# A change to a kernel

A Trainium2 kernel in raw Bass. Each change is traced through the code before it is run; then its result is given, and at the end why.

## The inputs

From the reference program:

~~~python
kernel_name = 'mk_hybrid_d2_jaxref_r8_0c78fb'
~~~

The reference program's inputs, by name, type and shape:

~~~text
L0_attn_a_x: float32 [4, 512, 128]
L0_attn_a_Wq: float32 [4, 128, 128]
L0_attn_a_Wk: float32 [4, 128, 128]
L0_attn_a_Wv: float32 [4, 128, 128]
L0_attn_a_Wo: float32 [4, 128, 128]
L0_attn_a_bo: float32 [4, 128]
L0_attn_a_ln1_g: float32 [4, 128]
L0_attn_a_ln1_b: float32 [4, 128]
L0_attn_a_W1: float32 [4, 128, 512]
L0_attn_a_b1: float32 [4, 512]
L0_attn_a_W2: float32 [4, 512, 128]
L0_attn_a_b2: float32 [4, 128]
L0_attn_a_ln2_g: float32 [4, 128]
L0_attn_a_ln2_b: float32 [4, 128]
L0_attn_b_w_attn: float32 [128, 384]
L0_attn_b_w_proj: float32 [128, 128]
L0_attn_b_embk: float32 [128, 8]
L0_attn_b_embv: float32 [128, 8]
L0_ffn_Wg: float32 [128, 8]
L0_ffn_bg: float32 [8]
L0_ffn_We: float32 [8, 128, 128]
L0_ffn_be: float32 [8, 128]
L1_attn_a_Wq: float32 [128, 128]
L1_attn_a_bq: float32 [128]
L1_attn_a_Wk: float32 [128, 128]
L1_attn_a_bk: float32 [128]
L1_attn_a_Wv: float32 [128, 128]
L1_attn_a_bv: float32 [128]
L1_attn_a_Wo: float32 [128, 128]
L1_attn_a_bo: float32 [128]
L1_attn_a_rel_k_emb: float32 [257, 8]
L1_attn_a_rel_v_emb: float32 [257, 8]
L1_attn_b_Wq: float32 [128, 128]
L1_attn_b_bq: float32 [128]
L1_attn_b_Wk: float32 [128, 128]
L1_attn_b_bk: float32 [128]
L1_attn_b_Wv: float32 [128, 128]
L1_attn_b_bv: float32 [128]
L1_attn_b_k_kernel: float32 [128, 256]
L1_attn_b_k_D: float32 [128]
L1_attn_b_ssm_kernel: float32 [128, 256]
L1_attn_b_D: float32 [128]
L1_attn_b_Wo: float32 [128, 128]
L1_attn_b_bo: float32 [128]
L1_ffn_wqkv: float32 [2, 128, 1536]
L1_ffn_q_scale: float32 [2, 64]
L1_ffn_k_scale: float32 [2, 64]
L1_ffn_wo: float32 [2, 512, 128]
L1_ffn_ln_g: float32 [2, 128]
L1_ffn_ln_b: float32 [2, 128]
L1_ffn_w1: float32 [2, 128, 682]
L1_ffn_b1: float32 [2, 682]
L1_ffn_w2: float32 [2, 341, 128]
L1_ffn_b2: float32 [2, 128]
~~~

## The kernel

This version passes the check below. Parts that the changes do not touch are left out, as marked.

~~~python
from contextlib import ExitStack
import concourse.bass as bass
from concourse import mybir
F32 = mybir.dt.float32
F32R = mybir.dt.float32r
ALU = mybir.AluOpType
ACT = mybir.ActivationFunctionType
AX = mybir.AxisListType
P = 128
C = 4
T = 512
NT = T // P
BANKS = 8
NEG = -1.0e30
EPS = 1e-5
DEPTH_A, DH_A, LOC, BUCKET = 4, 16, 4, 64
NB_A = T // BUCKET
HID_A = 4 * P
HEADS_R, D_R, QG = 16, 8, 8
GROUPS = T // QG
# ... lines 21 to 25 left out
DEPTH_W, HEADS_W, D_W, WIN = 2, 8, 64, 64
PAIRS = HEADS_W // 2
HID_W, HT_W = 341, 3
TAPS, DFT = 256, 384
FT = DFT // P
# ... lines 31 to 42 left out
WA, WA_W = columns([
    ("q_loc", 128), ("k_loc", 128), ("qkv", 256), ("o", 128), ("w1", HID_A), ("w2", HID_A),
    ("bo", 1), ("g1", 1), ("b1n", 1), ("b1", 4), ("b2", 1), ("g2", 1), ("b2n", 1)])
# ... lines 46 to 61 stand in the diff
        self.affine, self.rotations = affine, rotations
        self.c, self.w, self.i = c, w, i
        self.half, self.which, self.conv = half, which, conv
# ... lines 65 to 70 stand in the diff
LAST_READ = {
    "enter": STREAM,
# ... lines 73 to 82 left out
    "gate_turn": each("gate_turned", C),
    "expert": tuple(("expert_scaled", 16, 2 * (4 * e + 3) + a + 1) for a in range(2) for e in range(2)),
# ... lines 85 to 97 stand in the diff
    "h_project": each("h_projected", 3),
    "h_turn": (("h_turned", 1, 1),),
    "h_forward": each("h_transformed", 2),
# ... lines 101 to 108 stand in the diff
        n = seen.get(kind, 0)
        seen[kind] = n + 1
        lane = more.get("c", 0)
        if kind == "norm_mean":
            lane_norm[lane] += 1
        if kind == "shift":
            lane_shift[lane] += 1
        step = Step(kind, n, state["tile"], load=state["load"] if load is None else load, stream=state["stream"],
                    norm=lane_norm[lane], updated=tuple(lane_stream),
                    shift=lane_shift[lane], affine=seen.get("affine", 0),
# ... lines 119 to 125 stand in the diff
            state["stream"] += 1
            lane_stream[lane] = state["stream"]
        plan.append(step)
        return step
    def weights():
# ... lines 131 to 137 left out
    def stage_a():
        first = dict(src="inner", via="norm", dst="normed", gain=("g1", "b1n"), table=WA)
# ... lines 140 to 142 left out
        for layer in range(DEPTH_A):
            load = state["load"]
# ... lines 145 to 196 left out
        norm(src="outer", via="stream", dst="normed", gain=None, table=None)
# ... lines 198 to 208 left out
        norm(src="outer", via="stream", dst="normed", gain=None, table=None)
# ... lines 210 to 214 left out
    def stage_w():
        of_shifted = dict(src="shifted", via="shift", dst="normed", gain=("g", "b"), table=WW)
        weights()
        if seen.get("shift", 0) == 0:
            add("tables", which=2)
        for c in range(C):
            add("shift", c=c, via="norm")
        for layer in range(DEPTH_W):
# ... lines 223 to 246 stand in the diff
                        add("norm_scale", c=c - 1, **of_shifted)
                add("w_out", c=c)
            add("shift", c=3, via="stream")
            add("w_mlp", c=0)
# ... lines 251 to 269 left out
        norm(src="outer", via="stream", dst="normed", gain=None, table=None)
# ... lines 271 to 283 left out
    norm(src="outer", via="stream", dst="inner", gain=None, table=None)
# ... lines 285 to 289 left out
    norm(src="outer", via="stream", dst="inner", gain=None, table=None)
    stage_w()
    stage_h()
    norm(src="outer", via="stream", dst="inner", gain=None, table=None)
# ... lines 294 to 307 stand in the diff
            return ctx.enter_context(nc.sbuf_tensor(name, shape, dtype))
        sems = {}
        def sem(name):
            if name not in sems:
                sems[name] = ctx.enter_context(nc.semaphore(name))
            return sems[name]
        bank = [ctx.enter_context(nc.psum_tensor(f"bank{b}", [P, T], F32)) for b in range(BANKS)]
        tile_full = sem("tile_full")
        outer = sb("outer", [P, C, T])
        inner = sb("inner", [P, C, T])
# ... lines 318 to 320 left out
        shifted = sb("shifted", [P, C, T])
        const = sb("const", [P, CONST_W])
        slots = [sb(f"slot{s}", [P, SLOT]) for s in range(2)]
        table = sb("table", [P, 8192])
# ... lines 325 to 332 left out
        def carve(*shape):
            size = 1
            for s in shape:
                size *= s
            a = place[0][:, cursor[0]:cursor[0] + size]
            cursor[0] += size
            assert cursor[0] <= place[1], cursor[0]
            if len(shape) == 1:
                return a
            names = "abcd"[:len(shape)]
            return a.rearrange(f"p ({' '.join(names)}) -> p {' '.join(names)}",
                               **{n: s for n, s in zip(names[1:], shape[1:])})
# ... lines 345 to 351 left out
        TA = carve(2, 2, T)
# ... lines 353 to 372 left out
        VR = carve(C, NT, P + 2 * QG * D_R)
        PR, PTR = carve(2, T), carve(2, T)
        O2M, W2, TZ, ZR = carve(2, 64), carve(2, 8), carve(2, P), carve(2, P)
        NBR, RSR, RIR = carve(4), carve(8), carve(8)
# ... lines 377 to 383 left out
        position_heads = shifted
        key_table = table[:, 0:ET_W]
        value_table = table[:, 1024:1024 + EV_W * D_R]
        value_blocks = value_table.rearrange("p (b x) -> p b x", x=P * D_R)
# ... lines 388 to 397 stand in the diff
        GW = work[:, PAIRS * T + 2 * HT_W * T:PAIRS * T + 4 * HT_W * T].rearrange("p (a b c) -> p a b c", a=2, b=HT_W)
        SQW = centered
        RNW = squared
        rotary = table[:, 6144:8192].rearrange("p (a t) -> p a t", a=4)
# ... lines 402 to 415 left out
        ident = k_("ident")
        eps_col = k_("eps")
        def wt(step, table_, name, lo=0, width=None):
            a, w = table_[name]
            s = slots[step.load % 2]
            return s[:, a + lo:a + lo + (w if width is None else width)]
        def bc(ap, shape):
            return ap.broadcast_to(shape)
        def exact_(name):
            a, w = CONST[name]
            return exact[:, a - CONST["repeat"][0]:a - CONST["repeat"][0] + w]
# ... lines 427 to 433 stand in the diff
                eng.wait_ge(sem("shift_done"), C * s.shift + c + 1)
            elif s.via == "norm":
                eng.wait_ge(sem("norm_done"), C * (s.norm - (s.kind == "norm_mean")) + c + 1)
            else:
                eng.wait_ge(sem("stream_done"), s.updated[c])
        def reached(eng, name, count):
            if not isinstance(count, int) or count > 0:
                eng.wait_ge(sem(name), count)
        def score_columns(which, g, nk):
            return nk * P if which or g < 2 else (nk - 1) * P + (g + 1) * QG
        def core_steps(eng, which):
            start, before = C * GROUPS * which, None
            for per, rounds, place, nk in segments(which):
# ... lines 447 to 465 left out
                before = lambda back, group=group, rounds=rounds, per=per: group(rounds - 1, per + back)
# ... lines 467 to 475 left out
        def _(sp):
# ... lines 477 to 480 left out
            def tables(s):
                if s.which < 2:
# ... lines 483 to 486 left out
                    rows = ins["embk"][w].shape[1]
                    lo = T - rows if w == 0 else T - 1 - P
                    sp.dma_start(ET8[0:D_R, lo:lo + rows], ins["embk"][w]).then_inc(sem("embk_loaded"), 16)
                    padded = scratch[w]
                    embv = ins["embv"][w]
                    first = lo
                    sp.dma_start(padded[0:first, :], bc(embv[0:1, :], [first, D_R])).then_inc(sem("embv_padded"), 16)
                    sp.dma_start(padded[first:first + rows, :], embv).then_inc(sem("embv_padded"), 16)
# ... lines 495 to 497 left out
                    sp.wait_ge(sem("embk_widened"), 2 * w + 2)
                    for j in range(2 * QG):
                        shift = QG - 1 - j % QG
                        sp.dma_start(key_table[D_R * j:D_R * j + D_R, :], ET8[0:D_R, shift:shift + ET_W])\
                            .then_inc(sem("key_table"), 16)
                    sp.wait_ge(sem("embv_padded"), 48 * (w + 1))
                    sp.dma_start(value_table, bass.AP(padded.tensor, 0, [[D_R, P], [1, EV_W * D_R]]))\
                        .then_inc(sem("value_table"), 16)
                else:
                    sp.wait_ge(sem("r_head_copied"), 2 * CHUNKS)
                    sp.dma_start(table[:, 6144:8192], ins["rotary"]).then_inc(sem("rotary_loaded"), 16)
                    sp.dma_start(table[:, 0:6144], ins["dft"]).then_inc(sem("dft_loaded"), 16)
            def weights(s):
                if s.load >= 2:
# ... lines 512 to 517 stand in the diff
            def leave(s):
                sp.wait_ge(sem("token_out_done"), s.n + 1)
                sp.dma_start(out[s.c].rearrange("(a p) f -> p a f", p=P), token_out[:, s.c])\
# ... lines 521 to 535 stand in the diff
                return pe.matmul(o, l, r, start=start, stop=stop)
            def enter(s):
# ... lines 538 to 542 left out
            def leave(s):
                pe.wait_ge(sem("stream_done"), s.stream - C + s.c + 1)
# ... lines 545 to 548 left out
            def norm_mean(s):
                source_ready(pe, s, s.c)
                mm(take(s.k)[:, :], k_("mean"), streams[s.src][:, s.c, :]).then_inc(tile_full, 1)
# ... lines 552 to 565 left out
            def a_context(s):
# ... lines 567 to 574 left out
                for u in range(1, NB_A):
                    dst = o[0:64, (u - 1) * 65:u * 65]
# ... lines 577 to 582 left out
            def a_scores(s):
                b = s.c % 2
                pe.wait_ge(sem("a_local_copied"), 2 * (s.n // NT + 1))
                lo = 0 if s.w else P
# ... lines 587 to 635 left out
            def gate(s):
                o = take(s.k)
                for c in range(C):
                    pe.wait_ge(sem("norm_done"), C * s.norm + c + 1)
                    for a in range(NT):
                        dst = o[:, (c * NT + a) * 8:(c * NT + a + 1) * 8]
# ... lines 642 to 664 left out
            def r_project(s):
# ... lines 666 to 669 left out
                o = take(s.k + 2)
                for a in range(NT):
# ... lines 672 to 678 stand in the diff
                pe.wait_ge(sem("r_values_copied"), C * (s.which + 1))
# ... lines 680 to 703 left out
                def spread(G, g, Q, at, nk):
                    if g % 4 == 0:
# ... lines 706 to 709 left out
                        for half in range(2):
                            to = QG * D_R * (1 - half)
# ... lines 712 to 746 left out
            def r_out(s):
# ... lines 748 to 751 left out
                    last = mm(o, wt(s, WR, "o"), position_heads[:, s.c, :], start=False)
# ... lines 753 to 761 stand in the diff
            def w_value(s):
# ... lines 763 to 801 stand in the diff
                last.then_inc(tile_full, 1)
            def w_mlp(s):
                pe.wait_ge(sem("norm_done"), C * s.norm + s.c + 1)
                for j in range(HT_W):
                    mm(take(s.k + 2 * j)[:, :], wt(s, WW, "w1g", j * P, P), normed[:, s.c, :]).then_inc(tile_full, 1)
                    mm(take(s.k + 2 * j + 1)[:, :], wt(s, WW, "w1a", j * P, P), normed[:, s.c, :]).then_inc(tile_full, 1)
                o = take(s.k + 2 * HT_W)
                for j in range(HT_W):
                    pe.wait_ge(sem("w_gated"), HT_W * s.n + j + 1)
                    last = mm(o[:, :], wt(s, WW, "w2", j * P, P), HW[:, s.n % 2, j, :], start=(j == 0), stop=(j == HT_W - 1))
                last.then_inc(tile_full, 1)
            def h_kernels(s):
# ... lines 814 to 841 left out
            def h_forward(s):
# ... lines 843 to 851 left out
            def h_inverse(s):
# ... lines 853 to 858 left out
            def h_out(s):
                pe.wait_ge(sem("h_gated"), s.c + 1)
                mm(take(s.k)[:, :], wt(s, WH, "o"), VH[:, s.c, :]).then_inc(tile_full, 1)
            parts = dict(weights=lambda s: weights_here(pe, s), enter=enter, leave=leave, norm_mean=norm_mean, norm_scale=norm_scale, a_project=a_project, a_context=a_context,
# ... lines 863 to 869 stand in the diff
                if s.kind in parts:
                    parts[s.kind](s)
        @block.scalar
        def _(act):
            def full(k):
                act.wait_ge(tile_full, k + 1)
                return tile_of(k)
            def copy(dst, src):
                return act.activation(dst, src, ACT.Identity)
# ... lines 879 to 881 left out
            def norm_scale(s):
# ... lines 883 to 885 left out
                act.activation(squared[:, s.c, :], variance, ACT.Exp, scale=-0.5).then_inc(sem("norm_rstd"), 1)
            def a_project(s):
                b = s.c % 2
                copy(QL[:, b, :], full(s.k)[:, :]).then_inc(sem("a_local_copied"), 1)
                copy(KL[:, b, :], full(s.k + 1)[:, :]).then_inc(sem("a_local_copied"), 1)
# ... lines 891 to 894 left out
            def a_scores(s):
                i, lo = s.i % 2, (0 if s.w else P)
# ... lines 897 to 901 left out
            def a_turn(s):
                i = s.i % 2
                src, dst = full(s.k), TA[:, i, 0, :]
# ... lines 905 to 933 left out
            def core(s):
                def turned(G, g, Q, at, nk):
                    act.wait_ge(sem("r_turned"), G + 1)
                    copy(PTR[:, g % 2, 0:nk * P], bank[2 + g % 2][:, 0:nk * P]).then_inc(sem("r_turn_copied"), 1)
                def exps(G, g, Q, at, nk):
                    act.wait_ge(sem("r_max"), G + 1)
                    n = score_columns(s.which, g, nk)
                    act.activation(PR[:, g % 2, 0:n], bank[g % 2][:, 0:n], ACT.Exp, bias=NBR[:, g % 4:g % 4 + 1],
                                   accum_out=RSR[:, g % 8:g % 8 + 1]).then_inc(sem("r_exp"), 1)
                for st in core_steps(act, s.which):
                    st(turned, 8)
                    st(exps, 6)
# ... lines 946 to 952 stand in the diff
                act.activation(tile_of(s.k)[:, :], tile_of(s.k)[:, :], ACT.Ln, bias=eps_col[:, 1:2], scale=2.0 ** 30)\
                    .then_inc(sem("w_log"), 1)
                act.wait_ge(sem("w_log"), s.n + 1)
                if s.n >= 4:
                    act.wait_ge(sem("w_scaled"), s.n - 3)
                act.activation(RNW[:, s.n % 4, :], tile_of(s.k)[:, :], ACT.Exp, bias=eps_col[:, 2:3], scale=-0.5)\
                    .then_inc(sem("w_inverse"), 1)
            def w_value(s):
                for a in range(NT):
                    copy(VW[:, a, :], full(s.k + a)[:, :]).then_inc(sem("w_v_copied"), 1)
            def w_scores(s):
# ... lines 964 to 970 stand in the diff
                if s.n % 2 == 0:
                    return
                act.wait_ge(tile_full, s.k + 1)
                act.wait_ge(sem("w_turned"), s.n)
                v = "p (a b t) -> p a b t"
                lo = 0 if s.i else 1
# ... lines 977 to 984 stand in the diff
                        .then_inc(sem("w_gelu"), 1)
                act.preload_act_table_set("natural_log_exp_and_others")
            def h_kernels(s):
                act.wait_ge(tile_full, s.k + 1)
                copy(KNT[:, :, 0:TAPS], tile_of(s.k)[:, :].rearrange("p (a t) -> p a t", a=2)).then_inc(sem("h_taps"), 1)
                for v in range(2):
                    for part in range(2):
                        copy(SPEC[:, v, part, :], full(s.k + 1 + 2 * v + part)[:, 0:DFT]).then_inc(sem("h_spectra"), 1)
# ... lines 993 to 996 left out
            def h_turn(s):
                copy(KTH[:, s.n % 2, :, :].rearrange("p a t -> p (a t)"), full(s.k)[:, :]).then_inc(sem("h_turned"), 1)
            def h_forward(s):
                for part in range(2):
                    copy(XH[:, s.n % 2, part, :], full(s.k + part)[:, 0:DFT]).then_inc(sem("h_transformed"), 1)
            parts = dict(weights=lambda s: weights_here(act, s), norm_mean=norm_mean, norm_scale=norm_scale, a_project=a_project, a_context=a_context, a_scores=a_scores, a_turn=a_turn,
                         a_out=a_out, a_mlp=a_mlp, gate=gate, gate_turn=gate_turn, r_project=r_project, core=core, w_rotate=w_rotate,
                         w_length=w_length, w_value=w_value, w_scores=w_scores, w_turn=w_turn, w_heads=w_heads,
                         w_mlp=w_mlp, h_kernels=h_kernels, h_project=h_project, h_turn=h_turn, h_forward=h_forward)
# ... lines 1006 to 1011 left out
        def _(dve):
# ... lines 1013 to 1017 left out
            def full(k):
                dve.wait_ge(tile_full, k + 1)
                return tile_of(k)
            def tables(s):
# ... lines 1022 to 1024 left out
                rows = ins["embk"][w].shape[1]
                lo = T - rows if w == 0 else T - 1 - P
# ... lines 1027 to 1031 left out
            def enter(s):
                dve.tensor_copy(outer[:, s.c, :], full(s.k)[:, :]).then_inc(sem("stream_done"), 1)
            def leave(s):
                dve.tensor_copy(token_out[:, s.c].rearrange("p a f -> p (a f)"), full(s.k)[:, :])\
                    .then_inc(sem("token_out_done"), 1)
            def add_residual(s, k, stream, bias=None):
                o = full(k)[:, :]
                if bias is None:
                    step = dve.tensor_tensor(stream[:, s.c, :], o, stream[:, s.c, :], ALU.add)
# ... lines 1041 to 1185 left out
            def core(s):
# ... lines 1187 to 1207 left out
                def weigh(G, g, Q, at, nk):
                    by_value = bank[4 + g % 2][:, QG * D_R * (1 - g % 2):QG * D_R * (1 - g % 2) + P]
                    inverse = RIR[:, g % 8:g % 8 + 1]
# ... lines 1211 to 1219 left out
                def head_copy(G, g, Q, at, nk):
# ... lines 1221 to 1223 left out
                    dst = out_flat[:, bass.ds(at[0] * T + (at[1] - 3) * QG, 4 * QG)]
                    src = bank[7][:, 0:4 * QG]
                    if s.which == 0:
                        dve.tensor_copy(dst, src).then_inc(sem("r_head_copied"), 1)
                    else:
# ... lines 1229 to 1231 left out
                        dve.tensor_scalar(dst, src, wt(s, WR, "bv"), None, ALU.add).then_inc(sem("r_head_copied"), 1)
# ... lines 1233 to 1245 left out
            def r_out(s):
                add_residual(s, s.k, outer, wt(s, WR, "bo") if s.which else None)
            def w_rotate(s):
# ... lines 1249 to 1265 stand in the diff
                    dve.tensor_tensor_reduce(out=SW[:, s.n % 2, a, lo:256], in0=full(s.k + a)[:, lo:256],
                                             in1=k_("window_mask")[:, lo - 64:192], scale=-8.0, scalar=3e38,
                                             op0=ALU.add, op1=ALU.min, accum_out=small_w[:, s.n % 4, a:a + 1])\
                        .then_inc(sem("w_scored"), 1)
            def w_turn(s):
# ... lines 1271 to 1273 left out
                lo = 0 if s.i else 1
                o = full(s.k)
                if s.n:
# ... lines 1277 to 1289 stand in the diff
                for j in range(HT_W):
                    o = full(s.k + 2 * j + 1)[:, :]
                    dve.wait_ge(sem("w_gelu"), HT_W * s.n + j + 1)
                    dve.scalar_tensor_tensor(out=HW[:, s.n % 2, j, :], in0=o, scalar=wt(s, WW, "b1a", j, 1),
                                             in1=GW[:, s.n % 2, j, :], op0=ALU.add, op1=ALU.mult).then_inc(sem("w_gated"), 1)
                add_residual(s, s.k + 2 * HT_W, inner, wt(s, WW, "b2"))
            def h_forward(s):
# ... lines 1297 to 1302 left out
            def h_inverse(s):
                k = KH[:, s.c, :]
                dve.scalar_tensor_tensor(out=k, in0=k, scalar=wt(s, WH, "D" if s.conv else "k_D"), in1=full(s.k)[:, :],
                                         op0=ALU.mult, op1=ALU.add).then_inc(sem("h_convolved"), 1)
                dve.wait_ge(sem("h_convolved"), s.n + 1)
                if s.conv == 0:
                    dve.tensor_tensor(k, k, VH[:, s.c, :], ALU.mult).then_inc(sem("h_kv"), 1)
                else:
                    dve.tensor_tensor(VH[:, s.c, :], k, QH[:, s.c, :], ALU.mult).then_inc(sem("h_gated"), 1)
            def h_out(s):
                add_residual(s, s.k, outer, wt(s, WH, "bo"))
# ... lines 1314 to 1321 stand in the diff
                    parts[s.kind](s)
        @block.gpsimd
        def _(pool):
            half = P // 2
            def norm_scale(s):
                if s.gain:
                    pool.wait_ge(sem("norm_scaled"), s.affine + 1)
                    a = streams[s.dst][:, s.c, :]
                    pool.tensor_scalar(a, a, wt(s, s.table, s.gain[1]), None, ALU.add).then_inc(sem("norm_done"), 1)
                    pool.wait_ge(sem("norm_done"), C * s.norm + s.c + 1)
            def shift(s):
                reached(pool, "w_added", s.rotations)
                source_ready(pool, s, s.c)
                if s.n == 0:
                    pool.memset(shifted[half:P, :, 0:1], 0.0).then_inc(sem("first_cleared"), 1)
                    pool.wait_ge(sem("first_cleared"), 1)
                if s.c == 0 and s.via == "norm":
# ... lines 1339 to 1341 left out
                    pool.memset(PW[:, :, :, 0:WIN], 0.0).then_inc(sem("pad_cleared"), 1)
# ... lines 1343 to 1346 left out
            def core(s):
                def spread(G, g, Q, at, nk):
                    half, first = g % 2, at[1] - g % 4
# ... lines 1350 to 1365 left out
                def embed(G, g, Q, at, nk):
# ... lines 1367 to 1372 left out
                    dst = VR.rearrange("p l b c -> p (l b) c")[:, bass.ds(at[0] * NT, nk), room:room + QG * D_R]
                    src = value_blocks[:, blocks, at_group:at_group + QG * D_R]
                    pool.tensor_tensor(dst, src, bc(k_("ones")[:, 0:QG * D_R].unsqueeze(1), [P, nk, QG * D_R]), ALU.mult)\
                        .then_inc(sem("r_embedded"), 1)
                def own_head(G, g, Q, at, nk):
# ... lines 1378 to 1384 left out
                    pool.tensor_tensor(ZR[:, g % 2, :], TZ[:, g % 2, :], k_("head_mask"), ALU.mult).then_inc(sem("r_masked"), 1)
# ... lines 1386 to 1388 left out
                for st in core_steps(pool, s.which):
                    st(own_head, 9)
# ... lines 1391 to 1398 stand in the diff
                pool.tensor_tensor(YH[:, b, 0, :], M1[:, b, 0, :], M2[:, b, 1, :], ALU.subtract).then_inc(sem("h_product"), 1)
                pool.tensor_tensor(YH[:, b, 1, :], M1[:, b, 1, :], M2[:, b, 0, :], ALU.add).then_inc(sem("h_product"), 1)
            parts = dict(weights=lambda s: weights_here(pool, s), norm_scale=norm_scale, shift=shift, core=core, w_rotate=w_rotate, h_forward=h_forward)
# ... lines 1402 to 1405 left out
def shape_constants():
# ... lines 1407 to 1439 left out
    d = p % D_W
    half_idx = (2 * (d % (D_W // 2))).astype(np.float32)
    inv_freq = (np.float32(1.0) / np.float32(10000.0) ** (half_idx / np.float32(D_W))).astype(np.float32)
    t = np.arange(T, dtype=np.float32)
# ... lines 1444 to 1450 stand in the diff
    turn = np.arange(T)[:, None] * theta[None, :]
    forward = np.concatenate([np.cos(turn), -np.sin(turn)], 1).reshape(NT, P, 2 * DFT).transpose(1, 0, 2)
    inverse = np.concatenate([np.cos(turn).T, -np.sin(turn).T], 0) / DFT
    inverse = inverse.reshape(2 * FT, P, T).transpose(1, 0, 2)
    dft = np.concatenate([forward.reshape(P, -1), inverse.reshape(P, -1)], 1).astype(np.float32)
    return {"const": const, "rotary": rotary, "dft": dft}
def lay_out(inputs):
# ... lines 1458 to 1461 left out
        for key, value in parts.items():
# ... lines 1463 to 1466 left out
    def rows(w):
        tiles = -(-w.shape[0] // P)
        full = np.zeros((tiles * P, w.shape[1]), w.dtype)
        full[:w.shape[0]] = w
        return full.reshape(tiles, P, -1).transpose(1, 0, 2)
# ... lines 1472 to 1490 left out
    B = {k[10:]: v for k, v in inputs.items() if k.startswith("L1_attn_a_")}
    pack("wR1", WR, WR_W, {"q": B["Wq"].T, "k": B["Wk"].T, "v": B["Wv"].T, "o": B["Wo"].T, "bq": column(B["bq"]),
# ... lines 1493 to 1508 stand in the diff
    pack("wH", WH, WH_W, {"q": H["Wq"].T, "k": H["Wk"].T, "v": H["Wv"].T, "o": H["Wo"].T,
                          "kernels": np.concatenate([H["k_kernel"], H["ssm_kernel"]], 1),
# ... lines 1511 to 1533 left out
~~~

## The check

Each version is built for the chip and then run in the instruction-level simulator with its race detector on. The run must end, and the outputs must be finite and agree with the reference within bounds. A version can fail by a data race, a semaphore race, a deadlock, NaN or inf, wrong values, a read of memory that it has not written, or a refusal by the build. The simulator fills memory that was never written with NaN and refuses most reads of bytes that still belong to an earlier tile.

## Change 1, to the kernel above

~~~diff
--- before.py
+++ after.py
@@ -46,16 +46,17 @@
 WE, WE_W = columns([("experts", EXPERTS * P), ("gate", EXPERTS), ("be", P), ("bg", EXPERTS)])
 WR, WR_W = columns([("q", 128), ("k", 128), ("v", 128), ("o", 128), ("bq", 1), ("bk", 1), ("bv", 1), ("bo", 1)])
 WW, WW_W = columns([
-    ("q", 512), ("q_rot", 512), ("k", 512), ("k_rot", 512), ("v", 512), ("o", 512),
+    ("q", 512), ("k", 512), ("v", 512), ("o", 512),
     ("w1a", HT_W * P), ("w1g", HT_W * P), ("w2", HT_W * P),
-    ("qs", 1), ("qs_rot", 1), ("ks", 1), ("ks_rot", 1), ("g", 1), ("b", 1), ("b1a", HT_W), ("b1g", HT_W), ("b2", 1)])
+    ("qs", 1), ("ks", 1), ("g", 1), ("b", 1), ("b1a", HT_W), ("b1g", HT_W), ("b2", 1)])
 WH, WH_W = columns([("q", 128), ("k", 128), ("v", 128), ("o", 128), ("kernels", 2 * TAPS),
                     ("bq", 1), ("bk", 1), ("bv", 1), ("bo", 1), ("k_D", 1), ("D", 1)])
 SLOT = max(WA_W, WE_W, WR_W, WW_W, WH_W)
+SCALE_LAG = 3
 LOADS = ["A0", "A1", "A2", "A3", "E", "R0", "E", "R1", "W0", "W1", "H", "W0", "W1"]
 class Step:
     def __init__(self, kind, n, k, load, stream, norm, updated, shift, affine, rotations, c=0, w=0, i=0, half=0, which=0, conv=0,
-                 x="", pt=0, hp=0, src="", via="", dst="", gain=None, table=None, name=""):
+                 x="", pt=0, hp=0, src="", via="", dst="", gain=None, table=None, name="", u=0, tile=None):
         self.kind, self.n, self.k = kind, n, k
         self.load, self.stream, self.norm, self.shift = load, stream, norm, shift
         self.updated = updated
@@ -65,6 +66,7 @@
         self.x, self.pt, self.hp = x, pt, hp
         self.src, self.via, self.dst = src, via, dst
         self.gain, self.table, self.name = gain, table, name
+        self.u, self.tile = u, tile
 STREAM = (("stream_done", 1, 1),)
 def each(name, per, n=None):
     return tuple((name, per, i + 1) for i in range(n or per))
@@ -85,13 +87,12 @@
     "expert_out": STREAM,
     "r_project": (("r_q_copied", 1, 1), ("r_keys_split", 1, 1), ("r_values_copied", 1, 1)),
     "r_out": STREAM,
-    "w_rotate": (("w_cos", 1, 1), ("w_sin", 1, 1)),
+    "w_rotate": (("w_sin", 1, 1),),
     "w_length": (("w_inverse", 1, 1),),
     "w_value": each("w_v_copied", NT),
     "w_scores": each("w_scored", 2),
     "w_turn": (("w_turned", 1, 1),),
-    "w_values": (("w_normalised", 1, 1),),
-    "w_heads": (("w_heads_copied", 1, 1),),
+    "w_values": (("w_heads_copied", 1, 1),),
     "w_out": STREAM,
     "w_mlp": tuple((x, HT_W, j + 1) for j in range(HT_W) for x in ("w_gelu", "w_gated")) + STREAM,
     "h_kernels": (("h_taps", 1, 1),) + each("h_spectra", 4),
@@ -101,8 +102,12 @@
     "h_inverse": (("h_convolved", 1, 1),),
     "h_out": STREAM,
     "leave": (("token_out_done", 1, 1),)}
+HELD = (6, 7)
+SHORT = (0, 1, 2, 3, 4, 5)
+POOLS = {"w_values": HELD, "w_scores": SHORT, "w_turn": SHORT}
 def make_plan():
     plan, seen, released = [], {}, []
+    banks, before, newest = [], [], [-1] * BANKS
     state = {"tile": 0, "stream": 0, "load": -1}
     lane_norm, lane_shift, lane_stream = [-1] * C, [-1] * C, [0] * C
     def add(kind, load=None, **more):
@@ -119,7 +124,13 @@
                     rotations=seen.get("w_rotate", 0), **more)
         if kind == "norm_scale" and more["gain"]:
             seen["affine"] = seen.get("affine", 0) + 1
+        if kind == "core":
+            step.tile = tuple(newest)
         for name, a, b in LAST_READ.get(kind, ()):
+            b_ = min(POOLS.get(kind, range(BANKS)), key=lambda one: (newest[one], one))
+            banks.append(b_)
+            before.append(newest[b_])
+            newest[b_] = len(released)
             released.append((name, state["stream"] + 1 if name == "stream_done" else a * n + b))
         state["tile"] += len(LAST_READ.get(kind, ()))
         if kind in ("enter", "a_out", "a_mlp", "expert_out", "r_out", "w_out", "w_mlp", "h_out", "fold"):
@@ -223,24 +234,35 @@
             load = state["load"]
             for c in range(C):
                 order = [(x, pt) for pt in range(PAIRS) for x in ("q", "k")]
-                for j in range(len(order) + 1):
+                for j in range(len(order) + SCALE_LAG):
                     if j < len(order):
                         add("w_rotate", c=c, x=order[j][0], pt=order[j][1])
-                    if j:
+                    if 1 <= j <= len(order):
                         add("w_length", c=c, x=order[j - 1][0], pt=order[j - 1][1])
-                if c:
-                    add("shift", c=c - 1, via="stream")
-                add("w_value", c=c)
-                units = [(i, hp) for i in range(NT) for hp in range(PAIRS)]
-                for j in range(len(units) + 4):
+                    if j == len(order):
+                        if c:
+                            add("shift", c=c - 1, via="stream")
+                        add("w_value", c=c)
+                    if j >= SCALE_LAG:
+                        add("w_scale", c=c, x=order[j - SCALE_LAG][0], pt=order[j - SCALE_LAG][1])
+                units = [(i, hp) for hp in range(PAIRS) for i in range(NT)]
+                first = seen.get("w_scores", 0)
+                held = None
+                for j in range(len(units) + 3):
                     if j < len(units):
                         add("w_scores", c=c, i=units[j][0], hp=units[j][1])
                     if 1 <= j <= len(units):
-                        add("w_turn", c=c, i=units[j - 1][0], hp=units[j - 1][1])
+                        add("w_weigh", c=c, i=units[j - 1][0], hp=units[j - 1][1])
                     if 2 <= j <= len(units) + 1:
-                        add("w_values", c=c, i=units[j - 2][0], hp=units[j - 2][1])
-                    if 3 <= j <= len(units) + 2 and units[j - 3][1] == PAIRS - 1:
-                        add("w_heads", c=c, i=units[j - 3][0])
+                        add("w_turn", c=c, i=units[j - 2][0], hp=units[j - 2][1])
+                    if j >= 3:
+                        i, hp = units[j - 3]
+                        if i == 0:
+                            held = add("w_values", c=c, i=i, hp=hp, u=first + j - 3)
+                        else:
+                            add("w_values_on", c=c, i=i, hp=hp, u=first + j - 3, tile=held)
+                        if i == NT - 1:
+                            add("w_heads", c=c, hp=hp, tile=held)
                     if c and j == 3:
                         add("norm_mean", c=c - 1, **of_shifted)
                     if c and j == 9:
@@ -294,14 +316,14 @@
     stage_w()
     for c in range(C):
         add("leave", c=c)
-    return plan, released
+    return plan, released, banks, before
 def segments(which):
     per = GROUPS // NT
     if which == 0:
         return [(per, C, (lambda it, g, b=b: (it, per * b + g)), b + 1) for b in range(NT)]
     return [(per, GROUPS // per, (lambda it, g, c=c: (c, per * it + g, it)), NT) for c in range(C)]
 def hybrid_network(nc, ins, scratch, out):
-    plan, released = make_plan()
+    plan, released, bank_of, tile_before = make_plan()
     ctx = ExitStack()
     with ctx:
         def sb(name, shape, dtype=F32):
@@ -388,10 +410,9 @@
         cursor[0] = 0
         QW, KW = carve(PAIRS, T), carve(PAIRS, T)
         VW = carve(NT, T)
-        R1, R2 = carve(2, T), carve(2, T)
-        SW, PW = carve(2, 2, 256), carve(2, 2, 256)
+        R1, RS, R2 = carve(4, T), carve(4, T), carve(4, T)
+        SW, PW = carve(2, 2, 256), carve(3, 2, 256)
         TW = carve(2, T)
-        OW = carve(2, T)
         AW = carve(PAIRS, T)
         small_w = carve(4, 8)
         HW = work[:, PAIRS * T:PAIRS * T + 2 * HT_W * T].rearrange("p (a b c) -> p a b c", a=2, b=HT_W)
@@ -427,7 +448,7 @@
         def whole_words(ap):
             return ap.bitcast(F32)
         def tile_of(k):
-            return bank[k % BANKS]
+            return bank[bank_of[k]]
         block = ctx.enter_context(nc.Block())
         def source_ready(eng, s, c):
             if s.via == "shift":
@@ -512,6 +533,12 @@
                     sp.wait_ge(sem("stream_done"), stage_ends[s.load - 2])
                 src = ins["w" + s.name]
                 sp.dma_start(slots[s.load % 2][:, 0:src.shape[1]], src).then_inc(sem(f"slot{s.load % 2}_loaded"), 16)
+            def w_rotate(s):
+                sp.wait_ge(sem("w_sin"), s.n + 1)
+                step = D_W // 2
+                for a in range(0, P, step):
+                    to = a ^ step
+                    sp.dma_start(R2[to:to + step, s.n % 4, :], RS[a:a + step, s.n % 4, :]).then_inc(sem("w_swapped"), 16)
             def enter(s):
                 x = ins["x"][s.c].rearrange("(a p) f -> p a f", p=P)
                 sp.dma_start(token_io[:, s.c], x).then_inc(sem(f"x_loaded{s.c}"), 16)
@@ -521,15 +548,20 @@
                     .then_inc(sem("out_written"), 16)
             sp.dma_start(const[:, :], ins["const"]).then_inc(sem("const_loaded"), 16)
             order = [s for s in plan if s.kind == "enter"] + [s for s in plan if s.kind == "weights"][:2]
-            order += [s for s in plan if s.kind in ("weights", "tables", "leave") and s not in order]
+            loads = {s.load: s for s in plan if s.kind == "weights"}
+            for s in plan:
+                if s.kind == "w_rotate" and s.load + 1 in loads and loads[s.load + 1] not in order:
+                    order.append(loads[s.load + 1])
+                if s.kind in ("weights", "tables", "leave", "w_rotate") and s not in order:
+                    order.append(s)
             for s in order:
-                {"tables": tables, "weights": weights, "enter": enter, "leave": leave}[s.kind](s)
+                {"tables": tables, "weights": weights, "enter": enter, "leave": leave, "w_rotate": w_rotate}[s.kind](s)
             sp.wait_ge(sem("out_written"), 16 * C)
         @block.tensor
         def _(pe):
             def take(k):
-                if k >= BANKS:
-                    name, count = released[k - BANKS]
+                if tile_before[k] >= 0:
+                    name, count = released[tile_before[k]]
                     pe.wait_ge(sem(name), count)
                 return tile_of(k)
             def mm(o, l, r, start=True, stop=True):
@@ -672,7 +704,8 @@
                     last = mm(o[:, a * P:(a + 1) * P], y[:, a * P:(a + 1) * P], wt(s, WR, "v"))
                 last.then_inc(tile_full, 1)
             def core(s):
-                for name, count in released[s.k - BANKS:s.k]:
+                for k in s.tile:
+                    name, count = released[k]
                     pe.wait_ge(sem(name), count)
                 pe.wait_ge(sem("r_q_copied"), C * (s.which + 1))
                 pe.wait_ge(sem("r_keys_split"), C * (s.which + 1))
@@ -753,9 +786,7 @@
                 last.then_inc(tile_full, 1)
             def w_rotate(s):
                 pe.wait_ge(sem("shift_done"), C * s.shift + s.c + 1)
-                h = shifted[:, s.c, :]
-                mm(take(s.k)[:, :], wt(s, WW, s.x, s.pt * P, P), h).then_inc(tile_full, 1)
-                mm(take(s.k + 1)[:, :], wt(s, WW, s.x + "_rot", s.pt * P, P), h).then_inc(tile_full, 1)
+                mm(take(s.k)[:, :], wt(s, WW, s.x, s.pt * P, P), shifted[:, s.c, :]).then_inc(tile_full, 1)
             def w_length(s):
                 pe.wait_ge(sem("w_squared"), s.n + 1)
                 mm(take(s.k)[:, :], k_("pair_ones"), SQW[:, s.n % 4, :]).then_inc(tile_full, 1)
@@ -763,39 +794,39 @@
                 for a in range(NT):
                     mm(take(s.k + a)[:, :], shifted[:, s.c, a * P:(a + 1) * P], wt(s, WW, "v")).then_inc(tile_full, 1)
             def w_scores(s):
-                pe.wait_ge(sem("w_scaled"), 8 * (s.n // 16 + 1))
+                pe.wait_ge(sem("w_scaled"), 8 * (s.n // 16) + 2 * s.hp + 2)
                 lo = 0 if s.i else WIN
                 for a in range(2):
                     rows_ = slice(D_W * a, D_W * a + D_W)
                     mm(take(s.k + a)[:, WIN + lo:256], QW[rows_, s.hp, s.i * P:(s.i + 1) * P],
                        KW[rows_, s.hp, s.i * P - WIN + lo:(s.i + 1) * P]).then_inc(tile_full, 1)
             def w_turn(s):
-                pe.wait_ge(sem("w_exp"), s.n + 1)
+                pe.wait_ge(sem("w_weighed"), s.n + 1)
                 o = take(s.k)
                 for a in range(2):
                     for blk in range(0 if s.i else 1, 2):
                         last = pe.transpose(o[:, (2 * a + blk) * P:(2 * a + blk + 1) * P],
-                                            PW[:, s.n % 2, a, blk * P:(blk + 1) * P], ident)
-                last.then_inc(tile_full, 1)
+                                            PW[:, s.n % 3, a, blk * P:(blk + 1) * P], ident)
+                last.then_inc(tile_full, 1)
+            def head_values(s, o):
+                pe.wait_ge(sem("w_turned"), s.u + 1)
+                for blk in range(0 if s.i else 1, 2):
+                    for a in range(2):
+                        h = 2 * s.hp + a
+                        last = mm(o[a * 64:(a + 1) * 64, s.i * P:(s.i + 1) * P], VW[:, s.i - 1 + blk, h * 64:(h + 1) * 64],
+                                  TW[:, s.u % 2, (2 * a + blk) * P:(2 * a + blk + 1) * P],
+                                  start=(blk == (0 if s.i else 1)), stop=(blk == 1))
+                return last
             def w_values(s):
-                if s.i == 0 and s.hp == 0:
-                    pe.wait_ge(sem("w_v_copied"), NT * (s.n // 16 + 1))
-                pe.wait_ge(sem("w_turned"), s.n + 1)
-                o = take(s.k)
-                for a in range(2):
-                    h = 2 * s.hp + a
-                    for blk in range(0 if s.i else 1, 2):
-                        last = mm(o[:, a * 64:(a + 1) * 64], TW[:, s.n % 2, (2 * a + blk) * P:(2 * a + blk + 1) * P],
-                                  VW[:, s.i - 1 + blk, h * 64:(h + 1) * 64], start=(blk == (0 if s.i else 1)), stop=(blk == 1))
-                last.then_inc(tile_full, 1)
-            def w_heads(s):
-                pe.wait_ge(sem("w_normalised"), PAIRS * (s.n + 1))
-                o = take(s.k)
-                for pt in range(PAIRS):
-                    last = pe.transpose(o[:, pt * P:(pt + 1) * P], OW[:, s.i % 2, pt * P:(pt + 1) * P], ident)
-                last.then_inc(tile_full, 1)
+                if s.hp == 0:
+                    pe.wait_ge(sem("w_v_copied"), NT * (s.u // 16 + 1))
+                head_values(s, take(s.k)).then_inc(tile_full, 1)
+            def w_values_on(s):
+                last = head_values(s, tile_of(s.tile.k))
+                if s.i == NT - 1:
+                    last.then_inc(sem("w_valued"), 1)
             def w_out(s):
-                pe.wait_ge(sem("w_heads_copied"), NT * (s.n + 1))
+                pe.wait_ge(sem("w_heads_copied"), PAIRS * (s.n + 1))
                 o = take(s.k)
                 for pt in range(PAIRS):
                     last = mm(o[:, :], wt(s, WW, "o", pt * P, P), AW[:, pt, :], start=(pt == 0), stop=(pt == PAIRS - 1))
@@ -863,7 +894,7 @@
                          a_scores=a_scores, a_turn=a_turn, a_values=a_values, a_out=a_out, a_mlp=a_mlp, gate=gate, gate_turn=gate_turn,
                          expert=expert, expert_out=expert_out, r_project=r_project, core=core, r_out=r_out,
                          w_rotate=w_rotate, w_length=w_length, w_value=w_value, w_scores=w_scores, w_turn=w_turn,
-                         w_values=w_values, w_heads=w_heads, w_out=w_out, w_mlp=w_mlp, h_kernels=h_kernels,
+                         w_values=w_values, w_values_on=w_values_on, w_out=w_out, w_mlp=w_mlp, h_kernels=h_kernels,
                          h_project=h_project, h_turn=h_turn, h_forward=h_forward, h_inverse=h_inverse, h_out=h_out)
             pe.wait_ge(sem("const_loaded"), 16)
             for s in plan:
@@ -946,7 +977,7 @@
             def w_rotate(s):
                 if s.c == 0 and s.pt == 0 and s.x == "q":
                     act.wait_ge(sem("norm_done"), C * (s.norm + 1))
-                act.wait_ge(tile_full, s.k + 1)
+                full(s.k)
                 act.activation(SQW[:, s.n % 4, :], tile_of(s.k)[:, :], ACT.Square).then_inc(sem("w_squared"), 1)
             def w_length(s):
                 act.wait_ge(tile_full, s.k + 1)
@@ -964,7 +995,7 @@
                 lo = 64 if s.i else P
                 for a in range(2):
                     act.wait_ge(sem("w_scored"), 2 * s.n + a + 1)
-                    last = act.activation(PW[:, s.n % 2, a, lo:256], SW[:, s.n % 2, a, lo:256], ACT.Exp, scale=-1.0,
+                    last = act.activation(PW[:, s.n % 3, a, lo:256], SW[:, s.n % 2, a, lo:256], ACT.Exp, scale=-1.0,
                                           bias=small_w[:, s.n % 4, a:a + 1], accum_out=small_w[:, s.n % 4, 2 + a:3 + a])
                 last.then_inc(sem("w_exp"), 1)
             def w_turn(s):
@@ -977,8 +1008,8 @@
                 copy(TW[:, s.n % 2, :].rearrange(v, a=2, b=2)[:, :, lo:2, :], tile_of(s.k)[:, :].rearrange(v, a=2, b=2)[:, :, lo:2, :])\
                     .then_inc(sem("w_turned"), 1)
             def w_heads(s):
-                copy(AW[:, :, s.i * P:(s.i + 1) * P], full(s.k)[:, :].rearrange("p (a t) -> p a t", a=PAIRS))\
-                    .then_inc(sem("w_heads_copied"), 1)
+                act.wait_ge(sem("w_valued"), s.n + 1)
+                copy(AW[:, s.hp, :], tile_of(s.tile.k)[:, :]).then_inc(sem("w_heads_copied"), 1)
             def w_mlp(s):
                 for j in range(HT_W):
                     act.activation(GW[:, s.n % 2, j, :], full(s.k + 2 * j)[:, :], ACT.Gelu, bias=wt(s, WW, "b1g", j, 1))\
@@ -1249,17 +1280,17 @@
                 t = 0 if s.x == "q" else 2
                 if s.n == 0:
                     dve.wait_ge(sem("rotary_loaded"), 16)
-                reached(dve, "w_scaled", s.n - 1)
+                reached(dve, "w_scaled", s.n - 3)
                 dve.wait_ge(sem("w_squared"), s.n + 1)
-                dve.scalar_tensor_tensor(out=R1[:, s.n % 2, :], in0=full(s.k)[:, :], scalar=wt(s, WW, s.x + "s"),
+                dve.scalar_tensor_tensor(out=R1[:, s.n % 4, :], in0=full(s.k)[:, :], scalar=wt(s, WW, s.x + "s"),
                                          in1=rotary[:, t, :], op0=ALU.mult, op1=ALU.mult).then_inc(sem("w_cos"), 1)
-                dve.scalar_tensor_tensor(out=R2[:, s.n % 2, :], in0=full(s.k + 1)[:, :], scalar=wt(s, WW, s.x + "s_rot"),
+                dve.scalar_tensor_tensor(out=RS[:, s.n % 4, :], in0=full(s.k)[:, :], scalar=wt(s, WW, s.x + "s"),
                                          in1=rotary[:, t + 1, :], op0=ALU.mult, op1=ALU.mult).then_inc(sem("w_sin"), 1)
-            def w_length(s):
+            def w_scale(s):
                 dve.wait_ge(sem("w_added"), s.n + 1)
                 dve.wait_ge(sem("w_inverse"), s.n + 1)
                 dve.scalar_tensor_tensor(out=(QW if s.x == "q" else KW)[:, s.pt, :], in0=RNW[:, s.n % 4, :], scalar=1e12,
-                                         in1=R1[:, s.n % 2, :], op0=ALU.min, op1=ALU.mult).then_inc(sem("w_scaled"), 1)
+                                         in1=R1[:, s.n % 4, :], op0=ALU.min, op1=ALU.mult).then_inc(sem("w_scaled"), 1)
             def w_scores(s):
                 lo = 64 if s.i else P
                 for a in range(2):
@@ -1277,13 +1308,15 @@
                     dve.wait_ge(sem("w_turned"), s.n)
                 dve.tensor_copy(TW[:, s.n % 2, :].rearrange(v, a=2, b=2)[:, :, lo:2, :],
                                 o[:, :].rearrange(v, a=2, b=2)[:, :, lo:2, :]).then_inc(sem("w_turned"), 1)
-            def w_values(s):
-                o = full(s.k)
+            def w_weigh(s):
+                lo = 64 if s.i else P
                 inverse = small_w[:, s.n % 4, 4:6]
+                dve.wait_ge(sem("w_exp"), s.n + 1)
                 link(dve.reciprocal(inverse, small_w[:, s.n % 4, 2:4]))
-                dve.tensor_tensor(OW[:, s.i % 2, s.hp * P:(s.hp + 1) * P].rearrange("p (h d) -> p h d", h=2),
-                                  o[:, 0:P].rearrange("p (h d) -> p h d", h=2), bc(inverse.unsqueeze(2), [P, 2, D_W]),
-                                  ALU.mult).then_inc(sem("w_normalised"), 1)
+                for a in range(2):
+                    row = PW[:, s.n % 3, a, lo:256]
+                    last = dve.tensor_scalar(row, row, inverse[:, a:a + 1], None, ALU.mult)
+                last.then_inc(sem("w_weighed"), 1)
             def w_out(s):
                 add_residual(s, s.k, inner)
             def w_mlp(s):
@@ -1314,8 +1347,8 @@
             parts = dict(weights=lambda s: weights_here(dve, s), tables=tables, enter=enter, leave=leave, norm_mean=norm_mean, norm_scale=norm_scale, fold=fold, a_project=a_project,
                          a_linear=a_linear, a_context=a_context, a_scores=a_scores, a_turn=a_turn, a_values=a_values,
                          a_out=a_out, a_mlp=a_mlp, gate=gate, expert=expert, expert_out=expert_out, r_project=r_project,
-                         core=core, r_out=r_out, w_rotate=w_rotate, w_length=w_length, w_scores=w_scores, w_turn=w_turn,
-                         w_values=w_values, w_out=w_out, w_mlp=w_mlp, h_forward=h_forward, h_inverse=h_inverse, h_out=h_out)
+                         core=core, r_out=r_out, w_rotate=w_rotate, w_scale=w_scale, w_scores=w_scores, w_turn=w_turn,
+                         w_weigh=w_weigh, w_out=w_out, w_mlp=w_mlp, h_forward=h_forward, h_inverse=h_inverse, h_out=h_out)
             dve.wait_ge(sem("const_loaded"), 16)
             for s in plan:
                 if s.kind in parts:
@@ -1391,8 +1424,9 @@
                     st(embed, 7)
                     st(spread, 0)
             def w_rotate(s):
-                pool.wait_ge(sem("w_sin"), s.n + 1)
-                pool.tensor_tensor(R1[:, s.n % 2, :], R1[:, s.n % 2, :], R2[:, s.n % 2, :], ALU.add).then_inc(sem("w_added"), 1)
+                pool.wait_ge(sem("w_cos"), s.n + 1)
+                pool.wait_ge(sem("w_swapped"), 64 * (s.n + 1))
+                pool.tensor_tensor(R1[:, s.n % 4, :], R1[:, s.n % 4, :], R2[:, s.n % 4, :], ALU.add).then_inc(sem("w_added"), 1)
             def h_forward(s):
                 b = s.n % 2
                 pool.wait_ge(sem("h_multiplied"), s.n + 1)
@@ -1444,7 +1478,7 @@
     freqs = (t[None, :] * inv_freq[:, None]).astype(np.float32).astype(np.float64)
     base = (half_idx + 0.4 * D_W) / (1.4 * D_W)
     scale = base.astype(np.float64)[:, None] ** ((t - T // 2) / (WIN // 2))[None, :]
-    sign = np.where(d < D_W // 2, -1.0, 1.0)[:, None]
+    sign = np.where(d < D_W // 2, 1.0, -1.0)[:, None]
     cos, sin = np.cos(freqs), np.sin(freqs) * sign
     rotary = np.stack([cos * scale, sin * scale, cos / scale, sin / scale], 1).reshape(P, 4 * T).astype(np.float32)
     theta = np.pi * (np.arange(DFT) + 0.5) / DFT
@@ -1493,16 +1527,13 @@
                            "bk": column(B["bk"]), "bv": column(B["bv"]), "bo": column(B["bo"])})
     W = {k[7:]: v for k, v in inputs.items() if k.startswith("L1_ffn_")}
     inner = HEADS_W * D_W
-    swapped = np.arange(inner).reshape(HEADS_W, 2, D_W // 2)[:, ::-1].reshape(-1)
     for i in range(DEPTH_W):
         q, k, v = (W["wqkv"][i][:, j * inner:(j + 1) * inner] for j in range(3))
         twice = lambda a: column(np.concatenate([a, a]))
-        turned = lambda a: np.concatenate([a[D_W // 2:], a[:D_W // 2]])
         pack(f"wW{i}", WW, WW_W, {
-            "q": q, "q_rot": q[:, swapped], "k": k, "k_rot": k[:, swapped], "v": v, "o": rows(W["wo"][i]),
+            "q": q, "k": k, "v": v, "o": rows(W["wo"][i]),
             "w1a": W["w1"][i][:, :HID_W], "w1g": W["w1"][i][:, HID_W:], "w2": rows(W["w2"][i]),
-            "qs": twice(W["q_scale"][i]), "qs_rot": twice(turned(W["q_scale"][i])),
-            "ks": twice(W["k_scale"][i]), "ks_rot": twice(turned(W["k_scale"][i])),
+            "qs": twice(W["q_scale"][i]), "ks": twice(W["k_scale"][i]),
             "g": column(W["ln_g"][i]), "b": column(W["ln_b"][i]),
             "b1a": column(W["b1"][i][:HID_W]), "b1g": column(W["b1"][i][HID_W:]), "b2": column(W["b2"][i])})
     H = {k[10:]: v for k, v in inputs.items() if k.startswith("L1_attn_b_")}
~~~

### Trace

1. The hunks, in order.
- WW drops `q_rot`, `k_rot`, `qs_rot`, `ks_rot`; `SCALE_LAG = 3`; Step gains `u`, `tile`.
- LAST_READ: `w_rotate` has one tile, and `w_values` is released by `w_heads_copied`.
- `HELD`, `SHORT`, `POOLS`, `banks`, `before`, `newest` choose the PSUM bank of each tile; `core` keeps `tuple(newest)`.
- stage_w order: `w_scale` lags by 3, units run hp-major, and `w_weigh`, `w_values_on`, per-hp `w_heads` appear.
- Carving: R1, RS, R2 have four slots, PW three, OW is gone.
- SP: `w_rotate` issues four DMAs from RS to R2 on `w_swapped`; the order of weight loads changes.
- PE: `take`, `core`, `w_rotate`, `w_scores`, `w_turn`, `head_values`, `w_values_on`, `w_out`.
- ACT: PW index, `w_heads`. DVE: `w_rotate`, `w_scale`, `w_weigh`. Pool: the add waits on `w_cos` and `w_swapped`.
- Constants: the sign flips, packing drops the rotated weights.

2. Rotation values. RS holds q times qs times the signed sine at the source partition, and `to = a ^ step` with step 32 sends 0..31 to 32..63 and back, and likewise for 64..127. Destination d < 32 needs minus q[d+32]·sin, whose source has d >= 32 and now the sign -1. Cosine, sine and scale depend on `d % 32` only, so the source row has the right factor. The values agree.

3. Rotation slots. Step n uses slot n%4. DVE at step 4 has `reached(dve, "w_scaled", s.n - 3)`, so 1: scale 0 is done, hence add 0 and, if its wait is sound, swap 0. R1, RS and R2 slot 0 are then free. In plan order scale n-4 comes at j=n-1, before rotate n, on the same DVE queue, so this wait cannot block itself. RNW slot reuse has `w_scaled` at s.n-3 on ACT, which also matches.

4. Bank choice. Could a default-pool tile take a held bank that is still open, and wait for a `w_heads_copied` that lies later in the plan? The first held tile opens at j=3, just before `norm_mean`, so its bank is the newest and is not picked. At j=9 the tile opened at j=7 has been followed by six SHORT tiles (two scores and one turn at each of j=8 and 9), so its bank may be older than all six; but the other HELD bank is older still, its last tile dating from j=3 or earlier. `norm_scale` takes an older bank, and the open one survives. The next `w_values` picks the older HELD bank, whose release precedes it (the heads of hp=0 come at j=6). No cycle is found.

5. Accumulation in the held bank. For i=0 only blk=1 runs, with start and stop true; for i>0 blk=0 starts both a halves, blk=1 stops them. The two halves lie in different quadrants. A later start clears bits over the bank and quadrant, but earlier column blocks are complete and, as the Trainium skill's PSUM page states, the data stay. ACT reads only after `w_valued`, set by the i=3 matmul. `w_values` count n and `w_heads` count n both run per hp, so release n+1 matches.

6. PW has three slots. Could ACT's exp n overwrite slot n%3 before PE transposes unit n-3? At j=n-1 `w_turn` n-3 runs on DVE if even, on ACT if odd, and reads only after the transposed tile is full. DVE's score n follows that on its queue and ACT waits on `w_scored`. SW reuse is covered by `w_weigh` n-2 at j=n-1, which waits `w_exp` >= n-1. The reuse closes both ways. TW: transpose n at j=n+2 follows values n-2 at j=n+1 on PE, whose matmuls complete in order.

7. QW and KW: `8*(n//16)+2*hp+2` covers q and k of pair hp, since scales run q,k per pair. For unit 0 the value is 2; for the last unit of c=0 it is 8. VW and AW rewrites for the next c follow ACT's waits for `w_valued` and later tiles.

8. Space. R1 through AW now end at 17920 words, 17952 with `small_w`, against 14368 before. The size behind `place[1]` is in left-out lines, while the two slots shrink by 1026 words each. The printed lines do not decide it. GW ends at 8192, so PW's zero pad, at 13312 onwards, stays clear of it.

9. SP order. The load after the current one is placed before the first `w_rotate` of a stage and waits for the end of the stage two loads back, which precedes that rotation's stage. No dependence on a later swap is seen.

10. The swap semaphore. SP runs `sp.wait_ge(sem("w_sin"), s.n + 1)` and issues four DMAs, each `.then_inc(sem("w_swapped"), 16)`. Pool waits `64 * (s.n + 1)`. Can step 1's DMAs be in flight while step 0's are unfinished? DVE does rotate 0, 1, 2 and 3 with `reached` counts -3, -2, -1 and 0, so none of them waits for Pool. `w_sin` reaches 2 with no dependence on `w_swapped`, and SP does not wait on `w_swapped` at all. Thus up to four steps, sixteen DMAs, may count on one semaphore.

11. The consequence. Pool's wait for 64 may be met by, say, 60 from step 0 and 4 from step 1. The Trainium skill's DMA page says that completion is not FIFO per issuing engine, and that two DMAs in flight sharing one semaphore let a wait pass before the first has landed. Steps 0 and 1 use different R2 slots but one semaphore. Does another line close it? `w_cos` orders only DVE, and `w_sin` only the source. By contrast, the `key_table` DMAs share a semaphore, but the printed `slot0/1_loaded` and `x_loaded{c}` are separate names per buffer, and `embv_padded` is waited at its total before SP goes on. No line closes the swap. Midway, step 10 may be issued once scale 6 is done, while swaps 7, 8 and 9 are outstanding, so the situation persists.

12. Weighing. Banks, slots, accumulation and values close on printed lines. The wait in step 10 can be met by different increments on the very first rotations; the stale R2 read it permits is a consequence of the same fault. The forecast is that the race detector reports the semaphore `w_swapped` first; a simulator that took the DMAs of SP's queue as finishing in order would let it pass.

Verdict before the run: it fails with a semaphore race (chance of passing: 23 in 100).

### Result

The version failed with a semaphore race.

~~~text
SemaphoreRace: Pool (I-38187) waits for semaphore $119 w_swapped >= 64, which can be met by SP (I-127) (incremented it to 16), SP (I-128) (incremented it to 32), SP (I-129) (incremented it to 48), SP (I-130) (incremented it to 64) and also by SP (I-132) (incremented it to 80), SP (I-133) (incremented it to 96), SP (I-134) (incremented it to 112), SP (I-135) (incremented it to 128): on hardware the wait may pass after either.
~~~

## Trying a fix

Steps 10 and 11 found this fault: Pool (I-38187) needs w_swapped >= 64 from I-127 to I-130, yet I-132 to I-135, the next rotation's DMAs, count on the same semaphore. Each R2 slot needs its own count. No other printed DMA added by the change shares one.

~~~diff
--- before.py
+++ after.py
@@ -539,5 +539,6 @@
                 for a in range(0, P, step):
                     to = a ^ step
-                    sp.dma_start(R2[to:to + step, s.n % 4, :], RS[a:a + step, s.n % 4, :]).then_inc(sem("w_swapped"), 16)
+                    sp.dma_start(R2[to:to + step, s.n % 4, :], RS[a:a + step, s.n % 4, :])\
+                        .then_inc(sem(f"w_swapped{s.n % 4}"), 16)
             def enter(s):
                 x = ins["x"][s.c].rearrange("(a p) f -> p a f", p=P)
@@ -1426,5 +1427,5 @@
             def w_rotate(s):
                 pool.wait_ge(sem("w_cos"), s.n + 1)
-                pool.wait_ge(sem("w_swapped"), 64 * (s.n + 1))
+                pool.wait_ge(sem(f"w_swapped{s.n % 4}"), 64 * (s.n // 4 + 1))
                 pool.tensor_tensor(R1[:, s.n % 4, :], R1[:, s.n % 4, :], R2[:, s.n % 4, :], ALU.add).then_inc(sem("w_added"), 1)
             def h_forward(s):
~~~

Four DMAs of 16 make 64 per use of a slot. The next use, step n+4, follows Pool's wait through w_added, w_scaled and w_sin, so no uncounted increment races it. Three more semaphores are needed; number 119 leaves likely room. The main risk is a second fault that the first report hid, above all in PW's new place and its left-out clearing waits, or in the held banks. The traced orders make a pass more likely than not. Chance of passing: 77 in 100.

The patched version passed the check.

The run confirms that a count per slot removes the race, and no second fault showed; the patched version was not run on a chip. The patch cures the fault and keeps up to four swaps in flight, giving up three more semaphores and no part of the change. "Each R2 slot needs its own count" is too strong: a wait on SP for the earlier swap would also do, with less overlap.

## Why change 1 failed

The deciding rule is on the Trainium skill's DMA page: a DMA's +1s come from engines that finish independently, so with two DMAs in flight on one semaphore a wait may pass before the first has landed. Before the change PE made the second product from `q_rot` or `k_rot` and DVE wrote R2 itself, so no DMA stood between `w_sin` and Pool's add.

A chip could be harmed: the add could read R2 rows not yet landed (not run).

The trace in hindsight. The forecast was right. Step 10 decided it and holds: rotations 0 to 3 do get counts -3 to 0. The argument of step 11 about the first two swaps holds too, but its example of rotation 10 is false. Rotations 8 to 15 belong to c=1, and DVE runs scales 5, 6 and 7 at the end of c=0, before rotation 8. Scale 7 waits through `w_added` for swap 7, so swap 7 has landed before rotation 10. Rotation 6 is an example that holds: it needs scale 2 only, while swaps 3, 4 and 5 may be outstanding. In step 4, the parenthesis names the wrong heads for the `w_values` after j=9: that one, at j=11, takes the bank opened at j=7, which the heads of hp=1 at j=10 release. The conclusion of step 4 is unchanged. The message settles the doubt in step 12 about a simulator with in-order DMAs: the check objects to the first wait. Step 8 left the space total open because the size in `place[1]` is not printed; its 17952 and 14368 words recount correctly. The patched version passes with the same carving, bank pools and accumulation, so no fault the check detects remains in the matters of steps 4 to 8.

To carry over. When a change moves data by DMA inside a software pipeline with several slots, check whether the next step's DMA is ordered after the consumer's wait, or after the increments which that wait counts. If it is ordered after neither, a running total on one shared semaphore does not show which transfer landed.
